# A change to a kernel

A Trainium2 kernel in raw Bass. Each change is traced through the code before it is run; then its result is given, and at the end why.

## The inputs

The reference program's inputs, by name, type and shape:

~~~text
L0_attn_x: float32 [1, 2048, 128]
L0_attn_Wq: float32 [16, 128, 64]
L0_attn_Wk: float32 [16, 128, 64]
L0_attn_Wv: float32 [16, 128, 64]
L0_attn_Wp: float32 [1024, 128]
L0_attn_bp: float32 [128]
L0_attn_rel_table: float32 [33, 16]
L0_ffn_w_gate: float32 [352, 128]
L0_ffn_w_up: float32 [352, 128]
L0_ffn_w_down: float32 [128, 352]
~~~

## The kernel

This version passes the check below. Parts that the changes do not touch are left out, as marked.

~~~python
from contextlib import ExitStack
import concourse.bass as bass
from concourse import mybir
F32 = mybir.dt.float32
F16 = mybir.dt.float16
BF16 = mybir.dt.bfloat16
I32 = mybir.dt.int32
ALU = mybir.AluOpType
ACT = mybir.ActivationFunctionType
AX = mybir.AxisListType
RMAX = bass.bass_isa.ReduceOp.max
P = 128
T = 2048
C = 128
H = 16
D = 64
I = 352
BLOCK = 16
MAX_REL = 16
NT = T // P
NC4 = T // 512
NCH = T // 256
BAND = P + MAX_REL
VW = 2 * D + 2
BIG = 2.0 ** 100
EPS = 1e-5
GROUPS = []
# ... lines 28 to 31 left out
NG = len(GROUPS)
LAST_GROUP = [max(g for g in range(NG) if GROUPS[g][0] == c) for c in range(NCH)]
def group_columns(g):
    _, tiles = GROUPS[g]
    return tiles[-1][1] + tiles[-1][2]
# ... lines 37 to 47 left out
BANDED = [g for g in range(NG) if band_regions(g)]
N_BAND = sum(len(band_regions(g)) for g in range(NG))
def bands_through(g):
    return sum(len(band_regions(x)) for x in range(g + 1))
# ... lines 52 to 62 left out
MAX_ITEMS = max_items(range(NT // 2)) + max_items(range(NT // 2, NT))
NM = len(MAX_ITEMS)
assert NM == NG
HI_LAG, LO_LAG, LAG = 2, 3, 4
NR = 5
MAX_AT = 2
PEEL = 6
PRE_ITEMS = NM - MAX_AT
POOL_LO = {g for g in range(NG) if g in (1, 3, 5, 7, 9, 11, 13, 15, 16, 17, 19)}
DVE_HI = {g for g in range(NG) if g in (2, 4, 8, 12, 14, 16, 18)}
def through(g, kind):
    return sum(1 for x in range(g + 1) if x in kind)
ACT_HI = {g for g in range(NG) if g not in DVE_HI}
DVE_LO = {g for g in range(NG) if g not in POOL_LO}
BANK_USES = {1: ("proj", 1, 3), 3: ("mb", 0, 2), 5: ("mb", 0, 3), 9: ("mb", 1, 0), 11: ("mb", 1, 1),
             14: ("proj", 2, 0), 17: ("proj", 2, 1), 19: ("proj", 2, 2)}
ODD_USES = {7: ("tr", 0, 0), 12: ("tr", 0, 1), 16: ("tr", 0, 2)}
EVEN_USES = {4: ("tr", -1, 3)}
FIRST_USES = [("proj", 0, c) for c in range(NC4)] + [("mb", 0, 0), ("mb", 0, 1)] + [("proj", 1, c) for c in range(3)]
# ... lines 82 to 93 left out
def layer_kernel(nc, x, wq, wk, wv, wp, bp, rel_table, w_gate, w_up, w_down, out):
    band_dram = nc.dram_tensor("band_scratch", (2, H, P * (BAND + 1)), F32, kind="Internal").ap()
    with ExitStack() as ctx:
        def sb(name, shape, dt=F32):
            return ctx.enter_context(nc.sbuf_tensor(name, shape, dt))
        def pb(name, cols):
            return ctx.enter_context(nc.psum_tensor(name, [P, cols], F32))
        def sem(name):
            return ctx.enter_context(nc.semaphore(name))
        st = [pb("scoresT0", 1024), pb("scoresT1", 1024)]
        mx = pb("max_scores", 1024)
        ov = pb("out_acc", 512)
        misc = pb("misc", 512)
        xb = sb("x_tokens", [P, NT, C])
        xt = sb("x_channels", [P, T])
        vo = sb("v_then_out", [P, H, NT * VW // 2])
# ... lines 110 to 121 left out
        pr = sb("probs", [P, NR, 1024])
# ... lines 123 to 130 left out
        id32 = sb("id32", [P, P])
# ... lines 132 to 141 left out
        k8 = sb("scales", [P, 12])
        wraw = sb("w_raw", [P, 6 * C + I])
        wgu = sb("w_gate_up_t", [P, 2 * I])
        wd = sb("w_down_t", [P, 3, C])
        wp_sb = sb("wp", [P, H // 2, C])
        bp_sb = sb("bp", [P, C])
        amax = sb("amax", [P, 4 * I // BLOCK])
        qscale = sb("qscale", [P, 4 * I // BLOCK])
        qinv = sb("qinv", [P, 4 * I // BLOCK])
        bn = sb("bn", [P, 4, 6])
        mv = sb("mv", [P, 4, 2])
        rstd = sb("rstd", [P, 4])
        s_q = k8[:, 0:1]
        e_scale = k8[:, 1:2]
        f_scale = k8[:, 2:3]
        s_v = k8[:, 3:4]
        un_v = k8[:, 4:5]
        pf = pr[:].rearrange("p a b -> p (a b)")
        hf = pp[:].rearrange("p a b -> p (a b)").bitcast(F32)
        of = ops[:].rearrange("p a b -> p (a b)").bitcast(F32)
        qa, qb, res, x1 = pf[:, 0:1408], pf[:, 1408:2816], pf[:, 2816:3328], pf[:, 3328:3840]
        hid, hq, xq, yt = hf[:, 0:1408], hf[:, 1408:2816], hf[:, 2816:3328], hf[:, 3328:3840]
        hqt, xqt, wv_sb, wq_all, wk_all = (of[:, 0:1536], of[:, 1536:2048], of[:, 2048:3072], of[:, 3072:4096],
                                           of[:, 4096:5120])
        def ot(pair):
            v = vo[:].rearrange("p (q two) n -> p q (two n)", two=2)
            return v[:, bass.ds(pair, 1), 0:T].rearrange("p q n -> p (q n)")
# ... lines 169 to 185 left out
        band_done, lo_dve, lo_pool = sem("band_done"), sem("lo_dve"), sem("lo_pool")
        pv_done, rden_ready, norm_done = sem("pv_done"), sem("rden_ready"), sem("norm_done")
        tr_ready, tr_done = sem("tr_ready"), sem("tr_done")
        out_sem = sem("out_sem")
        mv_rd = sem("mv_rd")
        rstd_free = sem("rstd_free")
        y_ps, y_sb, yt_ps, x1_rd, var_rd, std_rd = (sem(n) for n in ("y_ps", "y_sb", "yt_ps", "x1_rd", "var_rd", "std_rd"))
        xq_rd, xqt_ps, xqt_rd, gu_ps, silu_rd, hid_rd, hq_rd, hqt_ps, hqt_rd, z_ps, fin_rd = (
            sem(n) for n in ("xq_rd", "xqt_ps", "xqt_rd", "gu_ps", "silu_rd", "hid_rd", "hq_rd", "hqt_ps", "hqt_rd",
                             "z_ps", "fin_rd"))
        def at(i, h, per, k):
            return i * (2 * per) + (h * per + k)
        def held(eng, value):
            if not isinstance(value, int):
                eng.compute_val(value)
            return value
        def load_w(sp, i, h):
            p = h % 2
            for n, w in enumerate((wq, wk)):
                src = w[bass.ds(i * 2 + h, 1), :, :].rearrange("o c d -> (o c) d")
                sp.dma_start(wqk[p][:, D * n:D * n + D], src).then_inc(w_loaded[p], 16)
        def shuffle(sp, i, h, half):
            p = h % 2
# ... lines 209 to 217 left out
            for dst, src in ((ma[p][0:D], t_hi[0:D]), (ma[p][D:P], t_hi[0:D]), (sa[p][D:P], t_lo[D:P]),
                             (mb[p][0:D], t_lo[0:D])):
                sp.dma_start(dst[:, cols], src[:, cols]).then_inc(shuf[half], 16)
        def load_v(sp, i, h):
            p = h % 2
# ... lines 223 to 226 left out
        def fetch(sp, i, h, more=True):
            shuffle(sp, i, h, 0)
            if more:
                sp.wait_ge(proj_ready, at(i, h - 1, NC4, NC4))
                load_w(sp, i, h + 1)
            shuffle(sp, i, h, 1)
            load_v(sp, i, h)
# ... lines 234 to 333 left out
        def keep_out(act, i, h, c):
            act.wait_ge(tr_ready, i * NC4 + ((h - 1) // 2 * NC4 + c + 1))
            act.activation(ot(i + (h - 1) // 2)[:, 512 * c:512 * c + 512], misc[:, 0:512], ACT.Copy).then_inc(tr_done, 1)
# ... lines 337 to 342 left out
        def prob_high(eng, i, h, g):
            eng.wait_ge(exp_done, at(i, h, NG, g + 1))
            if h or g >= 4:
                eng.wait_ge(pv_done, at(i, h, NG, g - 3))
            if g in BANDED:
                eng.wait_ge(band_done, at(i, h, N_BAND, bands_through(g)))
            n = group_columns(g)
            if g in DVE_HI:
                eng.tensor_copy(ph[g % 4][:, 0:n], pr[:, g % NR, 0:n]).then_inc(hi_dve, 1)
            else:
                eng.activation(ph[g % 4][:, 0:n], pr[:, g % NR, 0:n], ACT.Copy).then_inc(hi_act, 1)
        def band(pool, i, h, g):
            if g not in BANDED:
                return
            probs = held(pool, at(i, h, NG, g + 1))
            for col, w, b0 in band_regions(g):
                o = pr[:, g % NR, col:col + w]
                f = bias_factor[:, bass.ds(i * 2 + h, 1), b0:b0 + w].rearrange("p o n -> p (o n)")
                pool.wait_ge(bfac_ready, 1)
                pool.wait_ge(exp_done, probs)
                pool.tensor_tensor(o, o, f, ALU.mult).then_inc(band_done, 1)
        def prob_low(eng, i, h, g, done):
            kind, hi = (DVE_HI, hi_dve) if g in DVE_HI else (ACT_HI, hi_act)
            eng.wait_ge(hi, at(i, h, len(kind), through(g, kind)))
            n = group_columns(g)
            eng.tensor_tensor(pl[g % 4][:, 0:n], pr[:, g % NR, 0:n], ph[g % 4][:, 0:n], ALU.subtract).then_inc(done, 1)
        def qk_low(v, i, h, c):
            v.wait_ge(qk_hi, at(i, h, NC4, c + 1))
            cols = slice(512 * c, 512 * c + 512)
            v.scalar_tensor_tensor(t_lo[:, cols], misc[:, 0:512], s_q, t_hi[:, cols], ALU.mult, ALU.subtract)\
                .then_inc(qk_lo, 1)
        def max_reduce(v, i, h, n):
            segs, outs = MAX_ITEMS[n]
            v.wait_ge(mx_filled, at(i, h, NM, n + 1))
            keys, pitch = segs[0][2], segs[1][3]
            src = mx[:, 0:pitch * len(segs)].rearrange("p (s k) -> p s k", k=pitch)[:, :, 0:keys]
            flat = mxp[:].rearrange("p t n -> p (t n)")
            v.tensor_reduce(flat[:, outs[0]:outs[-1] + 1:outs[1] - outs[0]], src, AX.X, ALU.max).then_inc(mx_reduced, 1)
# ... lines 381 to 388 left out
        def normalise(v, i, h, c):
# ... lines 390 to 397 left out
            v.scalar_tensor_tensor(on[:, 2 * c:2 * c + 2, D * (h % 2):D * (h % 2) + D], o[:, :, 0:D], un_v,
                                   rden[:].rearrange("p (a o) -> p a o", o=1).to_broadcast([P, 2, D]),
                                   ALU.mult, ALU.mult).then_inc(norm_done, 1)
        def lagged(u, lag):
            return divmod(u - lag, NG)
        def slot(engine, eng, i, u, begin=0, end=10 ** 9):
# ... lines 404 to 426 left out
                if old(HI_LAG) and (u - HI_LAG) % NG in ACT_HI:
                    prob_high(eng, i, *lagged(u, HI_LAG))
            elif engine == "pool":
                if here:
                    band(eng, i, h, s)
                if old(LO_LAG) and (u - LO_LAG) % NG in POOL_LO:
                    prob_low(eng, i, *lagged(u, LO_LAG), lo_pool)
            elif engine == "dve":
                if use and use[0] == "proj":
                    qk_low(eng, i, use[1], use[2])
                if has_item:
                    max_reduce(eng, i, hm, item)
                if old(HI_LAG) and (u - HI_LAG) % NG in DVE_HI:
                    prob_high(eng, i, *lagged(u, HI_LAG))
                if old(LO_LAG) and (u - LO_LAG) % NG in DVE_LO:
                    prob_low(eng, i, *lagged(u, LO_LAG), lo_dve)
                if old(LAG):
                    hh, g = lagged(u, LAG)
                    if g in LAST_GROUP:
                        normalise(eng, i, hh, LAST_GROUP.index(g))
                if has_item and item in (NM0 - 1, NM - 1):
                    max_combine(eng, i, hm, item // (NM - 1))
        def steps(engine, eng):
            for u in range(PEEL):
                slot(engine, eng, 0, u)
            with eng.Fori(0, H // 2 - 1) as i:
                for u in range(PEEL, PEEL + 2 * NG):
                    slot(engine, eng, i, u)
            for u in range(PEEL, 2 * NG + LAG + 1):
                slot(engine, eng, H // 2 - 1, u, begin=0, end=2 * NG)
        def fp4(v, src, dst, a, b, n, link):
            nb = n // BLOCK
            blocks = lambda t: t[:, 0:n].rearrange("p (b e) -> p b e", e=BLOCK)
            wide = lambda t: t[:, 0:nb].rearrange("p (b o) -> p b o", o=1).to_broadcast([P, nb, BLOCK])
            link(v.tensor_reduce(amax[:, 0:nb], blocks(src), AX.X, ALU.max, apply_absolute_value=True))
            link(v.tensor_scalar(qscale[:, 0:nb], amax[:, 0:nb], 1.0 / 6.0, 1e-12, ALU.mult, ALU.max))
            link(v.reciprocal(amax[:, 0:nb], qscale[:, 0:nb]))
            link(v.tensor_scalar(qinv[:, 0:nb], amax[:, 0:nb], 1.0 - 2.0 ** -22, None, ALU.mult))
            link(v.tensor_tensor(blocks(a), blocks(src), wide(qinv), ALU.mult))
            link(v.tensor_scalar(b[:, 0:n].bitcast(I32), a[:, 0:n].bitcast(I32), 0x7F800000, None, ALU.bitwise_and))
            link(v.tensor_scalar(b[:, 0:n], b[:, 0:n], 1.0, 1.5 * 2.0 ** 22, ALU.max, ALU.mult))
            link(v.tensor_tensor(a[:, 0:n], a[:, 0:n], b[:, 0:n], ALU.add))
            link(v.tensor_tensor(a[:, 0:n], a[:, 0:n], b[:, 0:n], ALU.subtract))
            return lambda: v.tensor_tensor(blocks(dst), blocks(a), wide(qscale), ALU.mult)
        FP4_LINKS = 9
        block = ctx.enter_context(nc.Block())
        @block.sync
        def _(sp):
            sp.dma_start(xb[:], x[0].rearrange("(t p) c -> p t c", p=P)).then_inc(x_in, 16)
            load_w(sp, 0, 0)
            load_w(sp, 0, 1)
            sp.dma_start(wq_all.rearrange("c (h d) -> c h d", h=H), wq.rearrange("h c d -> c h d")).then_inc(w_in, 16)
            sp.dma_start(wk_all.rearrange("c (h d) -> c h d", h=H), wk.rearrange("h c d -> c h d")).then_inc(w_in, 16)
            sp.dma_start(wv_sb.rearrange("c (h d) -> c h d", h=H), wv.rearrange("h c d -> c h d")).then_inc(wv_in, 16)
            sp.wait_ge(consts, 1)
            rows = band_dram.rearrange("s h (p c) -> s h p c", c=BAND + 1)
            tiles = band_dram[:, :, 0:P * BAND].rearrange("s h (p c) -> s h p c", c=BAND)
            sp.dma_start(rows.rearrange("s h p c -> p (s h) c"),
                         zeros[:].rearrange("p (o c) -> p o c", o=1).to_broadcast([P, 2 * H, BAND + 1])).then_inc(zero_out, 16)
            sp.wait_ge(zero_out, 16)
            sp.wait_ge(band_row, 1)
            for s in range(2):
                vals = bands[0:H, MAX_REL * s:MAX_REL * s + MAX_REL].rearrange("h (o e) -> h o e", o=1)
                sp.dma_start(rows[s, :, :, s:s + MAX_REL], vals.to_broadcast([H, P, MAX_REL])).then_inc(band_out, 16)
            sp.wait_ge(band_out, 32)
            sp.dma_start(bias_factor[:], tiles[0].rearrange("h p c -> p h c")).then_inc(band_in, 16)
            sp.dma_start(pf[:, 0:H * BAND].rearrange("p (h c) -> p h c", h=H),
                         tiles[1].rearrange("h p c -> p h c")).then_inc(band_in, 16)
            shuffle(sp, 0, 0, 0)
            shuffle(sp, 0, 0, 1)
            sp.wait_ge(v_lo, 2 * NT)
            load_v(sp, 0, 0)
            fetch(sp, 0, 1)
            with sp.Fori(0, H // 2 - 2) as i:
                fetch(sp, i, 2)
                fetch(sp, i, 3)
            fetch(sp, H // 2 - 2, 2)
            fetch(sp, H // 2 - 2, 3, more=False)
            o = out[0].rearrange("(q t p) c -> q p t c", p=P, t=4)
            sp.sem_inc(out_sem, 16)
            with sp.Fori(0, NC4) as q:
                sp.wait_ge(fin_rd, q + 1)
                sp.dma_start(o[bass.ds(q, 1)].rearrange("o p t c -> p (o t) c"),
                             res.rearrange("p (t c) -> p t c", t=4)).then_inc(out_sem, 16)
            sp.wait_ge(out_sem, 16 * NC4 + 16)
        @block.gpsimd
        def _(pool):
            pool.memset(zeros[:], 0.0).then_inc(consts, 1)
            pool.memset(id32[:], 0.0).then_inc(consts, 1)
            pool.wait_ge(consts, 2)
            pool.affine_select(out=id32[:], in_=id32[:], compare_op=ALU.not_equal, fill=1.0, base=0,
                               pattern=[[-1, P]], channel_multiplier=1).then_inc(consts, 1)
            pool.memset(pick[:], 0.0).then_inc(consts, 1)
            pool.memset(stat[:], 0.0).then_inc(consts, 1)
            pool.wait_ge(consts, 5)
            pool.affine_select(out=pick[:, 0:MAX_REL], in_=pick[:, 0:MAX_REL], compare_op=ALU.not_equal, fill=1.0,
                               base=-MAX_REL, pattern=[[1, MAX_REL]], channel_multiplier=1).then_inc(consts, 1)
            pool.wait_ge(consts, 6)
            pool.affine_select(out=pick[:, MAX_REL:], in_=pick[:, MAX_REL:], compare_op=ALU.not_equal, fill=1.0,
                               base=-1, pattern=[[-1, MAX_REL]], channel_multiplier=1).then_inc(consts, 1)
            pool.wait_ge(consts, 7)
            pool.affine_select(out=pick[:], in_=pick[:], compare_op=ALU.not_equal, fill=-1.0, base=0,
                               pattern=[[0, 2 * MAX_REL]], channel_multiplier=1).then_inc(consts, 1)
            pool.tensor_copy(idb[:], id32[:]).then_inc(consts, 1)
            pool.tensor_copy(id16[:], id32[:]).then_inc(consts, 1)
            pool.memset(mask_t[:], 0.0).then_inc(consts, 1)
            pool.memset(mask_q[:], 0.0).then_inc(consts, 1)
            pool.wait_ge(consts, 12)
            pool.affine_select(out=mask_t[:], in_=mask_t[:], compare_op=ALU.is_ge, fill=-BIG, base=0,
                               pattern=[[1, P]], channel_multiplier=-1).then_inc(consts, 1)
            pool.affine_select(out=mask_q[:], in_=mask_q[:], compare_op=ALU.is_ge, fill=-BIG, base=MAX_REL,
                               pattern=[[-1, BAND]], channel_multiplier=1).then_inc(consts, 1)
            pool.memset(mxp[:], -BIG).then_inc(consts, 1)
            pool.memset(wraw[:], 0.0).then_inc(consts, 1)
            pool.memset(v16[:, :, :, D:D + 1], 1.0).then_inc(consts, 1)
            pool.memset(v16[:, :, :, VW - 1:VW], 0.0).then_inc(consts, 1)
            pool.wait_ge(stat_ready, 5)
            pool.partition_all_reduce(big[:], stat[:], P, RMAX).then_inc(big_ready, 1)
            pool.wait_ge(v_ready, 2 * NT)
            pool.wait_ge(stat_ready, 5)
            for p in range(2):
                pool.memset(sc[p][D:P, :], -(2.0 ** 15)).then_inc(consts, 1)
            pool.wait_ge(bfac_ready, 1)
            steps("pool", pool)
        CONSTS_1 = 18
        @block.scalar
        def _(act):
            act.wait_ge(consts, 16)
            for n, w in enumerate((w_gate, w_up)):
                for t in range(3):
                    rows = min(P, I - P * t)
                    act.dma_start(wraw[0:rows, C * (3 * n + t):C * (3 * n + t) + C], w[P * t:P * t + rows, :]).then_inc(t_in, 16)
            act.dma_start(wraw[:, 6 * C:6 * C + I], w_down).then_inc(t_in, 16)
            act.dma_start(table[0:2 * MAX_REL + 1, :], rel_table).then_inc(small_in, 16)
            act.dma_start(wp_sb[:], wp.rearrange("(q p) c -> p q c", p=P)).then_inc(small_in, 16)
            act.dma_start(bp_sb[:], bp.rearrange("(o c) -> o c", o=1).to_broadcast([P, C])).then_inc(small_in, 16)
            for c in range(NC4):
                act.wait_ge(xt_ready, c + 1)
                act.activation(xt[:, 512 * c:512 * c + 512], st[c % 2][:, 0:512], ACT.Copy).then_inc(xt_done, 1)
            act.wait_ge(band_in, 32)
            act.activation(bias_factor[:], bias_factor[:], ACT.Exp).then_inc(bfac_ready, 1)
            act.wait_ge(scales_ready, 1)
            for n in range(2 * NT):
                t, half = divmod(n, 2)
                act.wait_ge(v_ready, n + 1)
                if n == 0:
                    act.wait_ge(consts, CONSTS_1)
                act.activation(v16[:, 8 * half:8 * half + 8, t, 0:D],
                               st[n % 2][:, 0:512].rearrange("p (h d) -> p h d", d=D), ACT.Copy, scale=s_v).then_inc(v_hi, 1)
            rest = I - 2 * P
            for n in range(4):
                act.wait_ge(wt_ready, min(n, 2) + 1)
                src, dst = ((st[0][:, 0:I], wgu[:, 0:I]), (st[1][:, 0:I], wgu[:, I:2 * I]),
                            (mx[:, 0:2 * C], wd[:, 0:2, :].rearrange("p k c -> p (k c)")),
                            (mx[0:rest, 2 * C:3 * C], wd[0:rest, 2, :]))[n]
                act.activation(dst, src, ACT.Copy).then_inc(wt_done, 1)
            act.wait_ge(v_ready, 2 * NT)
            for kind, h, c in FIRST_USES:
                {"proj": qk_high, "mb": keep_max}[kind](act, 0, h, c)
            steps("act", act)
            with act.Fori(0, NC4) as q:
                act.wait_ge(y_ps, q + 1)
                act.activation(yt, st[0][:, 0:512], ACT.Copy).then_inc(y_sb, 1)
                act.wait_ge(var_rd, q * 2 + 1)
                act.activation(rstd[:], mv[:, :, 0], ACT.Sqrt).then_inc(std_rd, 1)
                act.wait_ge(xqt_ps, q + 1)
                act.activation(xqt, st[1][:, 0:512], ACT.Copy).then_inc(xqt_rd, 1)
                for t in range(4):
                    act.wait_ge(gu_ps, q * 4 + t + 1)
                    b = st[t % 2]
                    act.activation(hid[:, I * t:I * t + I], b[:, 0:I], ACT.Silu).then_inc(silu_rd, 1)
                for k in range(3):
                    rows = min(P, I - P * k)
                    act.wait_ge(hqt_ps, q * 3 + k + 1)
                    src = (st[0][:, 0:512], st[1][:, 0:512], mx[:, 0:512])[k]
                    act.activation(hqt[0:rows, 512 * k:512 * k + 512], src[0:rows], ACT.Copy).then_inc(hqt_rd, 1)
                act.wait_ge(var_rd, q * 2 + 2)
                act.activation(rstd[:], mv[:, :, 0], ACT.Sqrt).then_inc(std_rd, 1)
        @block.tensor
        def _(pe):
            pe.wait_ge(consts, 3)
            pe.wait_ge(x_in, 16)
            for c in range(NC4):
                if c >= 2:
                    pe.wait_ge(xt_done, c - 1)
                for n in range(4):
                    last = pe.transpose(st[c % 2][:, P * n:P * n + P], xb[:, 4 * c + n, :], id32[:])
                last.then_inc(xt_ready, 1)
            pe.wait_ge(consts, 8)
            pe.wait_ge(small_in, 48)
            pe.matmul(misc[0:H, 0:2 * MAX_REL], table[0:2 * MAX_REL + 1, :], pick[0:2 * MAX_REL + 1, :],
                      start=True, stop=True).then_inc(band_ps, 1)
            pe.wait_ge(xt_done, NC4)
            pe.wait_ge(wv_in, 16)
            for n in range(2 * NT):
# ... lines 622 to 624 left out
                pe.matmul(st[n % 2][:, 0:512], xt[:, P * t:P * t + P], wv_sb[:, 512 * half:512 * half + 512],
                          start=True, stop=True).then_inc(v_ready, 1)
            pe.wait_ge(v_lo, 2 * NT)
            pe.wait_ge(wquant, 1)
            for n in range(3):
                for t in range(3):
# ... lines 631 to 634 left out
                    else:
                        last = pe.transpose(mx[0:w, P * t:P * t + P], hq[:, 6 * C + P * t:6 * C + P * t + w], id32[:])
                last.then_inc(wt_ready, 1)
            pe.wait_ge(band_row, 1)
            for n, (kind, h, c) in enumerate(FIRST_USES):
# ... lines 640 to 651 left out
            pe.wait_ge(exp_done, H * NG)
            pe.wait_ge(tr_done, H // 2 * NC4)
            pe.wait_ge(norm_done, H * NCH)
            with pe.Fori(0, NC4) as q:
                for k in range(H // 2):
                    last = pe.matmul(st[0][:, 0:512], wp_sb[:, k, :],
                                     vo[:].rearrange("p (a two) n -> p a (two n)", two=2)[:, k, bass.ds(q * 512, 512)],
                                     start=(k == 0), stop=(k == H // 2 - 1))
                last.then_inc(y_ps, 1)
                pe.wait_ge(y_sb, q + 1)
                for n in range(4):
                    last = pe.transpose(misc[:, P * n:P * n + P], yt[:, P * n:P * n + P], id32[:])
                last.then_inc(yt_ps, 1)
                pe.wait_ge(xq_rd, q + 1)
                for n in range(4):
                    last = pe.transpose(st[1][:, P * n:P * n + P], xq[:, P * n:P * n + P], id32[:])
                last.then_inc(xqt_ps, 1)
                pe.wait_ge(xqt_rd, q + 1)
                for t in range(4):
                    b = st[t % 2]
                    if t >= 2:
                        pe.wait_ge(hid_rd, q * 4 + t - 1)
                    pe.matmul(b[:, 0:I], xqt[:, P * t:P * t + P], wgu[:, 0:I], start=True, stop=True)
                    pe.matmul(b[:, 512:512 + I], xqt[:, P * t:P * t + P], wgu[:, I:2 * I], start=True, stop=True)\
                        .then_inc(gu_ps, 1)
                pe.wait_ge(hq_rd, q + 1)
                for k in range(3):
                    rows = min(P, I - P * k)
                    dst = (st[0][:, 0:512], st[1][:, 0:512], mx[:, 0:512])[k]
                    for t in range(4):
                        last = pe.transpose(dst[0:rows, P * t:P * t + P], hq[:, I * t + P * k:I * t + P * k + rows], id32[:])
                    last.then_inc(hqt_ps, 1)
                pe.wait_ge(hqt_rd, q * 3 + 3)
                for t in range(4):
                    for k in range(3):
                        rows = min(P, I - P * k)
                        last = pe.matmul(ov[:, P * t:P * t + P], hqt[0:rows, 512 * k + P * t:512 * k + P * t + P],
                                         wd[0:rows, k, :], start=(k == 0), stop=(k == 2))
                last.then_inc(z_ps, 1)
        @block.vector
        def _(v):
            n_links = [0]
            def link(ins):
                n_links[0] += 1
                ins.then_inc(dve, 1)
                v.wait_ge(dve, n_links[0])
            v.wait_ge(consts, 5)
            v.wait_ge(small_in, 48)
            v.tensor_reduce(stat[0:2 * MAX_REL + 1, 3:4], table[0:2 * MAX_REL + 1, :], AX.X, ALU.max,
                            apply_absolute_value=True).then_inc(stat_ready, 1)
            v.wait_ge(x_in, 16)
            v.tensor_reduce(stat[:, 0:1], xb[:].rearrange("p t c -> p (t c)"), AX.X, ALU.max,
                            apply_absolute_value=True).then_inc(stat_ready, 1)
            v.wait_ge(w_in, 32)
            v.tensor_reduce(stat[:, 1:2], wq_all, AX.X, ALU.max, apply_absolute_value=True).then_inc(stat_ready, 1)
            v.tensor_reduce(stat[:, 2:3], wk_all, AX.X, ALU.max, apply_absolute_value=True).then_inc(stat_ready, 1)
            v.wait_ge(wv_in, 16)
            v.tensor_reduce(stat[:, 4:5], wv_sb, AX.X, ALU.max, apply_absolute_value=True).then_inc(stat_ready, 1)
            v.wait_ge(band_ps, 1)
            v.tensor_copy(bands[0:H, :], misc[0:H, 0:2 * MAX_REL]).then_inc(band_row, 1)
            v.wait_ge(big_ready, 1)
            floor, bound, inv = k8[:, 5:6], k8[:, 6:8], k8[:, 8:10]
# ... lines 714 to 735 left out
            v.scalar_tensor_tensor(bias_max[:], pf[:, 0:H * BAND].rearrange("p (h c) -> p h c", h=H), f_scale,
                                   mask_q[:].rearrange("p (o c) -> p o c", o=1).to_broadcast([P, H, BAND]),
                                   ALU.mult, ALU.add).then_inc(bmax_ready, 1)
            v.wait_ge(bmax_ready, 1)
            v.wait_ge(consts, CONSTS_1)
            for n in range(2 * NT):
# ... lines 742 to 744 left out
                v.scalar_tensor_tensor(v16[:, heads, t, D + 1:2 * D + 1], st[n % 2][:, 0:512].rearrange("p (h d) -> p h d", d=D),
                                       s_v, v16[:, heads, t, 0:D], ALU.mult, ALU.subtract).then_inc(v_lo, 1)
            v.wait_ge(t_in, 16 * 7)
            v.wait_ge(consts, 16)
            fp4(v, wraw, hq, qa, qb, 6 * C + I, link)().then_inc(wquant, 1)
            v.wait_ge(wquant, 1)
            for c in range(NC4):
# ... lines 752 to 759 left out
            steps("dve", v)
            v.wait_ge(tr_done, H // 2 * NC4)
            v.wait_ge(pv_done, H * NG)
            base = n_links[0]
            def ln_stats(q, k, tlink):
                for t in range(4):
                    tlink(v.bn_stats(bn[:, t, :], res[:, C * t:C * t + C]))
                v.memset(rstd[:], 0.0).then_inc(rstd_free, 1)
                for t in range(4):
                    v.bn_aggr(mv[:, t, :], bn[:, t, :]).then_inc(mv_rd, 1)
                v.wait_ge(mv_rd, q * 8 + 4 * k)
                v.wait_ge(rstd_free, q * 2 + k)
                tlink(v.tensor_copy(rstd[:], mv[:, :, 0]))
                tlink(v.tensor_scalar(mv[:, :, 1], mv[:, :, 1], EPS, None, ALU.add))
                tlink(v.reciprocal(mv[:, :, 0], mv[:, :, 1]))
                tlink(v.tensor_copy(mv[:, :, 1], rstd[:]))
                v.sem_inc(var_rd, 1)
                v.wait_ge(std_rd, q * 2 + k)
            def ln_apply(dst, tlink):
                for t in range(4):
                    tlink(v.tensor_scalar(dst[:, C * t:C * t + C], res[:, C * t:C * t + C], mv[:, t, 1:2],
                                          rstd[:, t:t + 1], ALU.subtract, ALU.mult))
            TAIL_LINKS = 2 * (8 + 4) + 2 + 2 * FP4_LINKS
            with v.Fori(0, NC4) as q:
                count = [0]
                def tlink(ins):
                    count[0] += 1
                    ins.then_inc(dve, 1)
                    v.wait_ge(dve, q * TAIL_LINKS + (base + count[0]))
                v.wait_ge(yt_ps, q + 1)
                v.wait_ge(out_sem, q * 16 + 16)
                tlink(v.tensor_tensor(res.rearrange("p (t c) -> p t c", t=4), misc[:, 0:512].rearrange("p (t c) -> p t c", t=4),
                                      xb[:, bass.ds(q * 4, 4), :], ALU.add))
                ln_stats(q, 1, tlink)
                ln_apply(x1, tlink)
                v.sem_inc(x1_rd, 1)
                fp4(v, x1, xq, qa, qb, 4 * C, tlink)().then_inc(xq_rd, 1)
                v.wait_ge(xq_rd, q + 1)
                for t in range(4):
                    v.wait_ge(silu_rd, q * 4 + t + 1)
                    h = hid[:, I * t:I * t + I]
                    v.tensor_tensor(h, h, st[t % 2][:, 512:512 + I], ALU.mult).then_inc(hid_rd, 1)
                v.wait_ge(hid_rd, q * 4 + 4)
                fp4(v, hid, hq, qa, qb, 4 * I, tlink)().then_inc(hq_rd, 1)
                v.wait_ge(z_ps, q + 1)
                tlink(v.tensor_tensor(res, x1, ov[:, 0:512], ALU.add))
                ln_stats(q, 2, tlink)
                for t in range(4):
                    c = slice(C * t, C * t + C)
                    tlink(v.tensor_scalar(res[:, c], res[:, c], mv[:, t, 1:2], rstd[:, t:t + 1], ALU.subtract, ALU.mult))
                v.sem_inc(fin_rd, 1)
                assert count[0] == TAIL_LINKS, count
_INS = ['L0_attn_x', 'L0_attn_Wq', 'L0_attn_Wk', 'L0_attn_Wv', 'L0_attn_Wp', 'L0_attn_bp', 'L0_attn_rel_table',
        'L0_ffn_w_gate', 'L0_ffn_w_up', 'L0_ffn_w_down']
_OUTS = [((1, T, C), 'float32')]
def kernel(**inputs):
# ... lines 816 to 821 left out
    for name in _INS:
        a = _np.ascontiguousarray(inputs[name])
        arrays[f"in_{name}_dram"] = a
        args.append(nc.dram_tensor(f"in_{name}_dram", a.shape, _mybir.dt.from_np(a.dtype), kind="ExternalInput").ap())
    for i, (shape, dtype) in enumerate(_OUTS):
        dt = _mybir.dt.from_np(_np.dtype(dtype))
        args.append(nc.dram_tensor(f"out_{i}_dram", shape, dt, kind="ExternalOutput").ap())
# ... lines 829 to 833 left out
~~~

## The check

Each version is built for the chip and then run in the instruction-level simulator with its race detector on. The run must end, and the outputs must be finite and agree with the reference within bounds. A version can fail by a data race, a semaphore race, a deadlock, NaN or inf, wrong values, a read of memory that it has not written, or a refusal by the build. The simulator fills memory that was never written with NaN and refuses most reads of bytes that still belong to an earlier tile.

## Change 1, to the kernel above

~~~diff
--- before.py
+++ after.py
@@ -150,7 +150,9 @@
         qinv = sb("qinv", [P, 4 * I // BLOCK])
         bn = sb("bn", [P, 4, 6])
         mv = sb("mv", [P, 4, 2])
+        ve = sb("variance_eps", [P, 4])
         rstd = sb("rstd", [P, 4])
+        xmax, xscale, xinv = (sb(n, [P, 4 * C // BLOCK]) for n in ("x_amax", "x_qscale", "x_qinv"))
         s_q = k8[:, 0:1]
         e_scale = k8[:, 1:2]
         f_scale = k8[:, 2:3]
@@ -159,7 +161,8 @@
         pf = pr[:].rearrange("p a b -> p (a b)")
         hf = pp[:].rearrange("p a b -> p (a b)").bitcast(F32)
         of = ops[:].rearrange("p a b -> p (a b)").bitcast(F32)
-        qa, qb, res, x1 = pf[:, 0:1408], pf[:, 1408:2816], pf[:, 2816:3328], pf[:, 3328:3840]
+        qa, qb, res, res2, xa = (pf[:, 0:1408], pf[:, 1408:2816], pf[:, 2816:3328], pf[:, 3328:3840], pf[:, 3840:4352])
+        xbb = pf[:, 4352:4864]
         hid, hq, xq, yt = hf[:, 0:1408], hf[:, 1408:2816], hf[:, 2816:3328], hf[:, 3328:3840]
         hqt, xqt, wv_sb, wq_all, wk_all = (of[:, 0:1536], of[:, 1536:2048], of[:, 2048:3072], of[:, 3072:4096],
                                            of[:, 4096:5120])
@@ -187,12 +190,10 @@
         pv_done, rden_ready, norm_done = sem("pv_done"), sem("rden_ready"), sem("norm_done")
         tr_ready, tr_done = sem("tr_ready"), sem("tr_done")
         out_sem = sem("out_sem")
-        mv_rd = sem("mv_rd")
-        rstd_free = sem("rstd_free")
-        y_ps, y_sb, yt_ps, x1_rd, var_rd, std_rd = (sem(n) for n in ("y_ps", "y_sb", "yt_ps", "x1_rd", "var_rd", "std_rd"))
-        xq_rd, xqt_ps, xqt_rd, gu_ps, silu_rd, hid_rd, hq_rd, hqt_ps, hqt_rd, z_ps, fin_rd = (
-            sem(n) for n in ("xq_rd", "xqt_ps", "xqt_rd", "gu_ps", "silu_rd", "hid_rd", "hq_rd", "hqt_ps", "hqt_rd",
-                             "z_ps", "fin_rd"))
+        y_ps, y_sb, yt_ps, res_rd, var_rd, std_rd = (sem(n) for n in ("y_ps", "y_sb", "yt_ps", "res_rd", "var_rd", "std_rd"))
+        xq_rd, xqt_ps, xqt_rd, gu_ps, silu_rd, hid_rd, hscale_rd, ha_rd, hr_rd, hq_rd, hqt_ps, hqt_rd, z_ps, fin_rd = (
+            sem(n) for n in ("xq_rd", "xqt_ps", "xqt_rd", "gu_ps", "silu_rd", "hid_rd", "hscale_rd", "ha_rd", "hr_rd",
+                             "hq_rd", "hqt_ps", "hqt_rd", "z_ps", "fin_rd"))
         def at(i, h, per, k):
             return i * (2 * per) + (h * per + k)
         def held(eng, value):
@@ -427,19 +428,19 @@
                 if old(HI_LAG) and (u - HI_LAG) % NG in ACT_HI:
                     prob_high(eng, i, *lagged(u, HI_LAG))
             elif engine == "pool":
+                if old(LO_LAG) and (u - LO_LAG) % NG in POOL_LO:
+                    prob_low(eng, i, *lagged(u, LO_LAG), lo_pool)
                 if here:
                     band(eng, i, h, s)
-                if old(LO_LAG) and (u - LO_LAG) % NG in POOL_LO:
-                    prob_low(eng, i, *lagged(u, LO_LAG), lo_pool)
             elif engine == "dve":
                 if use and use[0] == "proj":
                     qk_low(eng, i, use[1], use[2])
-                if has_item:
-                    max_reduce(eng, i, hm, item)
                 if old(HI_LAG) and (u - HI_LAG) % NG in DVE_HI:
                     prob_high(eng, i, *lagged(u, HI_LAG))
                 if old(LO_LAG) and (u - LO_LAG) % NG in DVE_LO:
                     prob_low(eng, i, *lagged(u, LO_LAG), lo_dve)
+                if has_item:
+                    max_reduce(eng, i, hm, item)
                 if old(LAG):
                     hh, g = lagged(u, LAG)
                     if g in LAST_GROUP:
@@ -455,20 +456,34 @@
             for u in range(PEEL, 2 * NG + LAG + 1):
                 slot(engine, eng, H // 2 - 1, u, begin=0, end=2 * NG)
         def fp4(v, src, dst, a, b, n, link):
-            nb = n // BLOCK
-            blocks = lambda t: t[:, 0:n].rearrange("p (b e) -> p b e", e=BLOCK)
-            wide = lambda t: t[:, 0:nb].rearrange("p (b o) -> p b o", o=1).to_broadcast([P, nb, BLOCK])
-            link(v.tensor_reduce(amax[:, 0:nb], blocks(src), AX.X, ALU.max, apply_absolute_value=True))
-            link(v.tensor_scalar(qscale[:, 0:nb], amax[:, 0:nb], 1.0 / 6.0, 1e-12, ALU.mult, ALU.max))
-            link(v.reciprocal(amax[:, 0:nb], qscale[:, 0:nb]))
-            link(v.tensor_scalar(qinv[:, 0:nb], amax[:, 0:nb], 1.0 - 2.0 ** -22, None, ALU.mult))
-            link(v.tensor_tensor(blocks(a), blocks(src), wide(qinv), ALU.mult))
+            scales = amax[:, 0:n // BLOCK], qscale[:, 0:n // BLOCK], qinv[:, 0:n // BLOCK]
+            fp4_scales(v, src, *scales, n, link)
+            link(fp4_divide(v, src, a, scales[2], n))
+            fp4_round(v, a, b, n, link)
+            return lambda: fp4_multiply(v, a, dst, scales[1], n)
+        def blocks(t, n):
+            return t[:, 0:n].rearrange("p (b e) -> p b e", e=BLOCK)
+        def wide(t, n):
+            return t.rearrange("p (b o) -> p b o", o=1).to_broadcast([P, n // BLOCK, BLOCK])
+        def fp4_scales(v, src, most, scale, inverse, n, link):
+            link(v.tensor_reduce(most, blocks(src, n), AX.X, ALU.max, apply_absolute_value=True))
+            link(v.tensor_scalar(scale, most, 1.0 / 6.0, 1e-12, ALU.mult, ALU.max))
+            link(v.reciprocal(most, scale))
+            link(v.tensor_scalar(inverse, most, 1.0 - 2.0 ** -22, None, ALU.mult))
+        def fp4_divide(eng, src, a, inverse, n):
+            return eng.tensor_tensor(blocks(a, n), blocks(src, n), wide(inverse, n), ALU.mult)
+        def fp4_round(v, a, b, n, link):
             link(v.tensor_scalar(b[:, 0:n].bitcast(I32), a[:, 0:n].bitcast(I32), 0x7F800000, None, ALU.bitwise_and))
             link(v.tensor_scalar(b[:, 0:n], b[:, 0:n], 1.0, 1.5 * 2.0 ** 22, ALU.max, ALU.mult))
             link(v.tensor_tensor(a[:, 0:n], a[:, 0:n], b[:, 0:n], ALU.add))
             link(v.tensor_tensor(a[:, 0:n], a[:, 0:n], b[:, 0:n], ALU.subtract))
-            return lambda: v.tensor_tensor(blocks(dst), blocks(a), wide(qscale), ALU.mult)
-        FP4_LINKS = 9
+        def fp4_multiply(eng, a, dst, scale, n):
+            return eng.tensor_tensor(blocks(dst, n), blocks(a, n), wide(scale, n), ALU.mult)
+        NH = 2 * I
+        def tile_pair(t, k):
+            return t[:, NH * k:NH * k + NH]
+        def half_scale(t, k):
+            return t[:, NH // BLOCK * k:NH // BLOCK * (k + 1)]
         block = ctx.enter_context(nc.Block())
         @block.sync
         def _(sp):
@@ -503,12 +518,10 @@
             fetch(sp, H // 2 - 2, 2)
             fetch(sp, H // 2 - 2, 3, more=False)
             o = out[0].rearrange("(q t p) c -> q p t c", p=P, t=4)
-            sp.sem_inc(out_sem, 16)
-            with sp.Fori(0, NC4) as q:
-                sp.wait_ge(fin_rd, q + 1)
-                sp.dma_start(o[bass.ds(q, 1)].rearrange("o p t c -> p (o t) c"),
-                             res.rearrange("p (t c) -> p t c", t=4)).then_inc(out_sem, 16)
-            sp.wait_ge(out_sem, 16 * NC4 + 16)
+            for c in range(NC4):
+                sp.wait_ge(fin_rd, c + 1)
+                sp.dma_start(o[c], res2.rearrange("p (t c) -> p t c", t=4)).then_inc(out_sem, 16)
+            sp.wait_ge(out_sem, 16 * NC4)
         @block.gpsimd
         def _(pool):
             pool.memset(zeros[:], 0.0).then_inc(consts, 1)
@@ -548,6 +561,15 @@
                 pool.memset(sc[p][D:P, :], -(2.0 ** 15)).then_inc(consts, 1)
             pool.wait_ge(bfac_ready, 1)
             steps("pool", pool)
+            for c in range(NC4):
+                for k in range(2):
+                    pool.wait_ge(hscale_rd, 2 * c + k + 1)
+                    fp4_divide(pool, tile_pair(hid, k), tile_pair(qa, k), half_scale(qinv, k), NH).then_inc(ha_rd, 1)
+                for k in range(2):
+                    pool.wait_ge(hr_rd, 2 * c + k + 1)
+                    if c:
+                        pool.wait_ge(hqt_ps, 2 * c)
+                    fp4_multiply(pool, tile_pair(qa, k), tile_pair(hq, k), half_scale(qscale, k), NH).then_inc(hq_rd, 1)
         CONSTS_1 = 18
         @block.scalar
         def _(act):
@@ -584,24 +606,44 @@
             for kind, h, c in FIRST_USES:
                 {"proj": qk_high, "mb": keep_max}[kind](act, 0, h, c)
             steps("act", act)
-            with act.Fori(0, NC4) as q:
-                act.wait_ge(y_ps, q + 1)
-                act.activation(yt, st[0][:, 0:512], ACT.Copy).then_inc(y_sb, 1)
-                act.wait_ge(var_rd, q * 2 + 1)
-                act.activation(rstd[:], mv[:, :, 0], ACT.Sqrt).then_inc(std_rd, 1)
-                act.wait_ge(xqt_ps, q + 1)
-                act.activation(xqt, st[1][:, 0:512], ACT.Copy).then_inc(xqt_rd, 1)
-                for t in range(4):
-                    act.wait_ge(gu_ps, q * 4 + t + 1)
-                    b = st[t % 2]
-                    act.activation(hid[:, I * t:I * t + I], b[:, 0:I], ACT.Silu).then_inc(silu_rd, 1)
-                for k in range(3):
-                    rows = min(P, I - P * k)
-                    act.wait_ge(hqt_ps, q * 3 + k + 1)
-                    src = (st[0][:, 0:512], st[1][:, 0:512], mx[:, 0:512])[k]
-                    act.activation(hqt[0:rows, 512 * k:512 * k + 512], src[0:rows], ACT.Copy).then_inc(hqt_rd, 1)
-                act.wait_ge(var_rd, q * 2 + 2)
-                act.activation(rstd[:], mv[:, :, 0], ACT.Sqrt).then_inc(std_rd, 1)
+            def keep_y(c):
+                act.wait_ge(y_ps, c + 1)
+                if c:
+                    act.wait_ge(yt_ps, c)
+                act.activation(yt, misc[:, 0:512], ACT.Copy).then_inc(y_sb, 1)
+            def root(n):
+                act.wait_ge(var_rd, n)
+                act.activation(rstd[:], ve[:], ACT.Sqrt).then_inc(std_rd, 1)
+            def silu(c, t):
+                act.wait_ge(gu_ps, 4 * c + t + 1)
+                if c:
+                    act.wait_ge(ha_rd, 2 * c - 1 + t // 2)
+                act.activation(hid[:, I * t:I * t + I], st[t % 2][:, 0:I], ACT.Silu).then_inc(silu_rd, 1)
+            keep_y(0)
+            for c in range(NC4 + 1):
+                if c < NC4:
+                    root(2 * c + 1 - (c > 0))
+                    act.wait_ge(xqt_ps, c + 1)
+                    act.activation(xqt, ov[:, 0:512], ACT.Copy).then_inc(xqt_rd, 1)
+                    if c + 1 < NC4:
+                        keep_y(c + 1)
+                    silu(c, 0)
+                    silu(c, 1)
+                if c:
+                    for k in range(2):
+                        act.wait_ge(hqt_ps, 2 * (c - 1) + k + 1)
+                        if c > 1 and k == 0:
+                            act.wait_ge(z_ps, c - 1)
+                        for n in range(2):
+                            src = mx[:, 256 * n:256 * n + 256]
+                            last = act.activation(hqt[:, 512 * n + 256 * k:512 * n + 256 * k + 256], src, ACT.Copy)
+                        last = act.activation(hqt[0:rest, 1024 + 256 * k:1024 + 256 * k + 256], mx[0:rest, 512:768], ACT.Copy)
+                        last.then_inc(hqt_rd, 1)
+                if c < NC4:
+                    silu(c, 2)
+                    silu(c, 3)
+                if c:
+                    root(2 * c + (c < NC4))
         @block.tensor
         def _(pe):
             pe.wait_ge(consts, 3)
@@ -652,42 +694,63 @@
             pe.wait_ge(exp_done, H * NG)
             pe.wait_ge(tr_done, H // 2 * NC4)
             pe.wait_ge(norm_done, H * NCH)
-            with pe.Fori(0, NC4) as q:
+            def attend(c):
+                if c:
+                    pe.wait_ge(res_rd, c)
                 for k in range(H // 2):
-                    last = pe.matmul(st[0][:, 0:512], wp_sb[:, k, :],
-                                     vo[:].rearrange("p (a two) n -> p a (two n)", two=2)[:, k, bass.ds(q * 512, 512)],
+                    last = pe.matmul(misc[:, 0:512], wp_sb[:, k, :],
+                                     vo[:].rearrange("p (a two) n -> p a (two n)", two=2)[:, k, 512 * c:512 * c + 512],
                                      start=(k == 0), stop=(k == H // 2 - 1))
                 last.then_inc(y_ps, 1)
-                pe.wait_ge(y_sb, q + 1)
+            def turn_y(c):
+                pe.wait_ge(y_sb, c + 1)
                 for n in range(4):
                     last = pe.transpose(misc[:, P * n:P * n + P], yt[:, P * n:P * n + P], id32[:])
                 last.then_inc(yt_ps, 1)
-                pe.wait_ge(xq_rd, q + 1)
-                for n in range(4):
-                    last = pe.transpose(st[1][:, P * n:P * n + P], xq[:, P * n:P * n + P], id32[:])
-                last.then_inc(xqt_ps, 1)
-                pe.wait_ge(xqt_rd, q + 1)
-                for t in range(4):
-                    b = st[t % 2]
-                    if t >= 2:
-                        pe.wait_ge(hid_rd, q * 4 + t - 1)
-                    pe.matmul(b[:, 0:I], xqt[:, P * t:P * t + P], wgu[:, 0:I], start=True, stop=True)
-                    pe.matmul(b[:, 512:512 + I], xqt[:, P * t:P * t + P], wgu[:, I:2 * I], start=True, stop=True)\
-                        .then_inc(gu_ps, 1)
-                pe.wait_ge(hq_rd, q + 1)
-                for k in range(3):
-                    rows = min(P, I - P * k)
-                    dst = (st[0][:, 0:512], st[1][:, 0:512], mx[:, 0:512])[k]
+            def gate_up(c, t):
+                b = st[t % 2]
+                if 4 * c + t >= 2:
+                    pe.wait_ge(hid_rd, 4 * c + t - 1)
+                pe.matmul(b[:, 0:I], xqt[:, P * t:P * t + P], wgu[:, 0:I], start=True, stop=True)
+                pe.matmul(b[:, 512:512 + I], xqt[:, P * t:P * t + P], wgu[:, I:2 * I], start=True, stop=True)\
+                    .then_inc(gu_ps, 1)
+            attend(0)
+            turn_y(0)
+            for c in range(NC4 + 1):
+                if c + 1 < NC4:
+                    attend(c + 1)
+                if c < NC4:
+                    pe.wait_ge(xq_rd, c + 1)
+                    for n in range(4):
+                        last = pe.transpose(ov[:, P * n:P * n + P], xq[:, P * n:P * n + P], id32[:])
+                    last.then_inc(xqt_ps, 1)
+                    pe.wait_ge(xqt_rd, c + 1)
+                    gate_up(c, 0)
+                    gate_up(c, 1)
+                if c:
+                    for k in range(2):
+                        pe.wait_ge(hq_rd, 2 * (c - 1) + k + 1)
+                        if k or c > 1:
+                            pe.wait_ge(hqt_rd, 2 * (c - 1) + k)
+                        for n in range(3):
+                            rows = min(P, I - P * n)
+                            for t in range(2):
+                                a = I * (2 * k + t) + P * n
+                                last = pe.transpose(mx[0:rows, 256 * n + P * t:256 * n + P * t + P], hq[:, a:a + rows], id32[:])
+                        last.then_inc(hqt_ps, 1)
+                if c < NC4:
+                    gate_up(c, 2)
+                    gate_up(c, 3)
+                if c:
+                    pe.wait_ge(hqt_rd, 2 * c)
                     for t in range(4):
-                        last = pe.transpose(dst[0:rows, P * t:P * t + P], hq[:, I * t + P * k:I * t + P * k + rows], id32[:])
-                    last.then_inc(hqt_ps, 1)
-                pe.wait_ge(hqt_rd, q * 3 + 3)
-                for t in range(4):
-                    for k in range(3):
-                        rows = min(P, I - P * k)
-                        last = pe.matmul(ov[:, P * t:P * t + P], hqt[0:rows, 512 * k + P * t:512 * k + P * t + P],
-                                         wd[0:rows, k, :], start=(k == 0), stop=(k == 2))
-                last.then_inc(z_ps, 1)
+                        for n in range(3):
+                            rows = min(P, I - P * n)
+                            last = pe.matmul(ov[:, P * t:P * t + P], hqt[0:rows, 512 * n + P * t:512 * n + P * t + P],
+                                             wd[0:rows, n, :], start=(n == 0), stop=(n == 2))
+                    last.then_inc(z_ps, 1)
+                if c + 1 < NC4:
+                    turn_y(c + 1)
         @block.vector
         def _(v):
             n_links = [0]
@@ -760,55 +823,59 @@
             steps("dve", v)
             v.wait_ge(tr_done, H // 2 * NC4)
             v.wait_ge(pv_done, H * NG)
-            base = n_links[0]
-            def ln_stats(q, k, tlink):
+            def norm(src, dst, n):
                 for t in range(4):
-                    tlink(v.bn_stats(bn[:, t, :], res[:, C * t:C * t + C]))
-                v.memset(rstd[:], 0.0).then_inc(rstd_free, 1)
+                    last = v.bn_stats(bn[:, t, :], src[:, C * t:C * t + C])
+                link(last)
                 for t in range(4):
-                    v.bn_aggr(mv[:, t, :], bn[:, t, :]).then_inc(mv_rd, 1)
-                v.wait_ge(mv_rd, q * 8 + 4 * k)
-                v.wait_ge(rstd_free, q * 2 + k)
-                tlink(v.tensor_copy(rstd[:], mv[:, :, 0]))
-                tlink(v.tensor_scalar(mv[:, :, 1], mv[:, :, 1], EPS, None, ALU.add))
-                tlink(v.reciprocal(mv[:, :, 0], mv[:, :, 1]))
-                tlink(v.tensor_copy(mv[:, :, 1], rstd[:]))
-                v.sem_inc(var_rd, 1)
-                v.wait_ge(std_rd, q * 2 + k)
-            def ln_apply(dst, tlink):
+                    last = v.bn_aggr(mv[:, t, :], bn[:, t, :])
+                link(last)
+                link(v.tensor_scalar(ve[:], mv[:, :, 1], EPS, None, ALU.add))
+                v.reciprocal(ve[:], ve[:]).then_inc(var_rd, 1)
+                v.wait_ge(std_rd, n)
                 for t in range(4):
-                    tlink(v.tensor_scalar(dst[:, C * t:C * t + C], res[:, C * t:C * t + C], mv[:, t, 1:2],
-                                          rstd[:, t:t + 1], ALU.subtract, ALU.mult))
-            TAIL_LINKS = 2 * (8 + 4) + 2 + 2 * FP4_LINKS
-            with v.Fori(0, NC4) as q:
-                count = [0]
-                def tlink(ins):
-                    count[0] += 1
-                    ins.then_inc(dve, 1)
-                    v.wait_ge(dve, q * TAIL_LINKS + (base + count[0]))
-                v.wait_ge(yt_ps, q + 1)
-                v.wait_ge(out_sem, q * 16 + 16)
-                tlink(v.tensor_tensor(res.rearrange("p (t c) -> p t c", t=4), misc[:, 0:512].rearrange("p (t c) -> p t c", t=4),
-                                      xb[:, bass.ds(q * 4, 4), :], ALU.add))
-                ln_stats(q, 1, tlink)
-                ln_apply(x1, tlink)
-                v.sem_inc(x1_rd, 1)
-                fp4(v, x1, xq, qa, qb, 4 * C, tlink)().then_inc(xq_rd, 1)
-                v.wait_ge(xq_rd, q + 1)
-                for t in range(4):
-                    v.wait_ge(silu_rd, q * 4 + t + 1)
-                    h = hid[:, I * t:I * t + I]
-                    v.tensor_tensor(h, h, st[t % 2][:, 512:512 + I], ALU.mult).then_inc(hid_rd, 1)
-                v.wait_ge(hid_rd, q * 4 + 4)
-                fp4(v, hid, hq, qa, qb, 4 * I, tlink)().then_inc(hq_rd, 1)
-                v.wait_ge(z_ps, q + 1)
-                tlink(v.tensor_tensor(res, x1, ov[:, 0:512], ALU.add))
-                ln_stats(q, 2, tlink)
-                for t in range(4):
-                    c = slice(C * t, C * t + C)
-                    tlink(v.tensor_scalar(res[:, c], res[:, c], mv[:, t, 1:2], rstd[:, t:t + 1], ALU.subtract, ALU.mult))
-                v.sem_inc(fin_rd, 1)
-                assert count[0] == TAIL_LINKS, count
+                    last = v.tensor_scalar(dst[:, C * t:C * t + C], src[:, C * t:C * t + C], mv[:, t, 0:1],
+                                           rstd[:, t:t + 1], ALU.subtract, ALU.mult)
+                return last
+            for c in range(NC4 + 1):
+                if c > 1:
+                    v.wait_ge(fin_rd, c - 1)
+                if c < NC4:
+                    x1 = xb[:, 4 * c:4 * c + 4, :].rearrange("p t c -> p (t c)")
+                    v.wait_ge(yt_ps, c + 1)
+                    v.tensor_tensor(res, misc[:, 0:512], x1, ALU.add).then_inc(res_rd, 1)
+                    v.wait_ge(res_rd, c + 1)
+                    link(norm(res, x1, 2 * c + 1 - (c > 0)))
+                    fp4_scales(v, x1, xmax[:], xscale[:], xinv[:], 4 * C, link)
+                    link(fp4_divide(v, x1, xa, xinv[:], 4 * C))
+                    fp4_round(v, xa, xbb, 4 * C, link)
+                    if c:
+                        v.wait_ge(xqt_ps, c)
+                    fp4_multiply(v, xa, xq, xscale[:], 4 * C).then_inc(xq_rd, 1)
+                if c:
+                    for k in range(2):
+                        v.wait_ge(ha_rd, 2 * (c - 1) + k + 1)
+                        fp4_round(v, tile_pair(qa, k), tile_pair(qb, k), NH, link)
+                        v.sem_inc(hr_rd, 1)
+                if c < NC4:
+                    for k in range(2):
+                        for t in (2 * k, 2 * k + 1):
+                            v.wait_ge(silu_rd, 4 * c + t + 1)
+                            h = hid[:, I * t:I * t + I]
+                            v.tensor_tensor(h, h, st[t % 2][:, 512:512 + I], ALU.mult).then_inc(hid_rd, 1)
+                    for k in range(2):
+                        v.wait_ge(hid_rd, 4 * c + 2 * k + 2)
+                        if c and k == 0:
+                            v.wait_ge(hq_rd, 2 * c)
+                        fp4_scales(v, tile_pair(hid, k), half_scale(amax, k), half_scale(qscale, k), half_scale(qinv, k), NH, link)
+                        v.sem_inc(hscale_rd, 1)
+                if c:
+                    x1 = xb[:, 4 * c - 4:4 * c, :].rearrange("p t c -> p (t c)")
+                    v.wait_ge(z_ps, c)
+                    link(v.tensor_tensor(res, x1, ov[:, 0:512], ALU.add))
+                    if c > 1:
+                        v.wait_ge(out_sem, 16 * (c - 1))
+                    norm(res, res2, 2 * c + (c < NC4)).then_inc(fin_rd, 1)
 _INS = ['L0_attn_x', 'L0_attn_Wq', 'L0_attn_Wk', 'L0_attn_Wv', 'L0_attn_Wp', 'L0_attn_bp', 'L0_attn_rel_table',
         'L0_ffn_w_gate', 'L0_ffn_w_up', 'L0_ffn_w_down']
 _OUTS = [((1, T, C), 'float32')]
~~~

### Trace

1. Hunks in order.
   - Allocations: `ve` [P,4]; `xmax`, `xscale`, `xinv` [P,32].
   - Views of `pf`: `x1` goes; `res2` 3328:3840, `xa` 3840:4352 and `xbb` 4352:4864 come.
   - Semaphores: `mv_rd`, `rstd_free`, `x1_rd` go; `res_rd`, `hscale_rd`, `ha_rd`, `hr_rd` come.
   - `slot`: Pool does `prob_low` before `band`; DVE does `max_reduce` after the probability work.
   - `fp4` is split into scales, divide, round and multiply.
   - Sync: output from `res2`, unrolled.
   - Pool: a tail doing divide and multiply.
   - ACT, PE, DVE: the tail becomes a skewed pipeline of `NC4 + 1` = 5 trips. y moves from `st[0]` to `misc`, the xq transposes to `ov`, the hq transposes to `mx`.

2. Space and views. `pr` has 5*1024 = 5120 columns, so 4864 fits. Growth is 16 + 3*128 = 400 bytes per partition; the whole total cannot be formed from printed lines. `half_scale` covers 704/16 = 44 columns, twice 44 is 88, the width of `amax`. The early call has 1120/16 = 70. Shapes hold.

3. Slot reorder: can it deadlock? Pool at u now waits in `prob_low(u-3)` before `band(u)`. That needs the high part of u-3, issued at slot u-1 by ACT or DVE. The high part needs `band_done` of u-3, issued by Pool three slots back. DVE's `max_reduce` now waits behind `prob_high(u-2)` and `prob_low(u-3)`, which need exp of u-2 and ACT work of slot u-1. The printed waits of `prob_low` and `prob_high` point to older slots. The PE and ACT parts of `slot` and `max_fill` are left out, so a PE dependence on `mx_reduced` cannot be followed fully. No printed cycle exists, and counts do not change.

4. `misc`, one bank. `attend(0)` comes after `tr_done`, `exp_done` and `norm_done` totals, so `keep_out` has read it. ACT reads on `y_ps >= c+1`; `turn_y(c)` writes after `y_sb >= c+1`; DVE reads after `yt_ps >= c+1` and increments `res_rd`. `attend(c+1)` waits `res_rd >= c+1`. For c = 0, 1, 2 the values are 1, 2, 3. `yt` is rewritten by `keep_y(c)` only after `yt_ps >= c`. All three engines alternate with a wait each time.

5. `ov` holds two things: is z(c-1) overwritten by the next xq transposes, which wait only on `xq_rd`? Trip c on PE writes xq(c), waits `xqt_rd >= c+1`, then writes z(c-1). DVE reads z(c-1) at the end of trip c, linked, and only afterwards, in trip c+1, produces `xq_rd` c+2. PE waits that value before its transposes of trip c+1. In trip 4 there is no xq; z(3) follows `hq_rd` 7 and 8, which follow `hr_rd` 7 and 8 from DVE trip 4, after the read of z(2). The wait `pe.wait_ge(xq_rd, c + 1)` closes it for c up to 3.

6. `mx` and `hqt`. Pieces n = 0, 1, 2 take columns 0:256, 256:512, 512:768; no transpose crosses a bank. PE waits `hqt_rd >= 2(c-1)+k`: none for (1,0), 1 for (1,1), 2 for (2,0), 7 for (4,1). ACT copies to `512n+256k`, and the z matmul reads `512n+128t` with t = 2k+t', so layouts agree; 96 rows for n = 2 in both. `hqt` is overwritten after `z_ps >= c-1`, that is z(c-2) finished.

   Only the last of three ACT copies increments. The Trainium skill, on PSUM, calls the ScalarE and VectorE queues strict FIFO, so the earlier copies precede the last.

7. `st`. `gate_up(c,t)` waits `hid_rd >= 4c+t-1`, the multiply two tiles earlier on the same buffer, itself after its `silu_rd`. At c=1, t=0 that is 3, tile (0,2). ACT reads bank 0 of the buffer and DVE bank 1. The matmuls finish reading `xqt` before the next trip's transposes raise `xqt_ps`, since PE completes in program order.

8. `hid`, `qa`, `hq` through Pool.
   - `silu(c,t)` waits `ha_rd >= 2c-1+t//2`; Pool's divide of half k in chunk c-1 is number 2(c-1)+k+1 = 2c-1+k. Equal.
   - DVE rounds `qa` on `ha_rd`, linked, then `hr_rd`; Pool multiplies on `hr_rd >= 2c+k+1`.
   - `hq` is rewritten after `hqt_ps >= 2c`, both halves transposed.
   - Are `qscale` and `qa` rewritten too soon? Before scales of chunk c DVE waits `hq_rd >= 2c`, so both multiplies of chunk c-1 are complete, and the divide that overwrites `qa` waits on the later `hscale_rd`.
   - Both Pool operations are fp32 on SBUF only, legal for the engine.
   `sem_inc` on `hscale_rd` and `hr_rd` comes after a link wait, so no data is in flight.

9. Norm numbering. DVE: 1 in trip 0; 2 and 3 in trip 1; 4 and 5; 6 and 7; 8 in trip 4. ACT `root`: 1; 2, 3; 4, 5; 6, 7; 8. They agree. `ve` = var+EPS, reciprocal, then Sqrt gives rstd; mean is `mv[:, t, 0:1]`. Four `bn_stats` share one link. Could the first be unfinished? The wait is on the fourth, and the FIFO pipeline finishes the first earlier. `rstd` is reused only after `link(norm(...))` or `fin_rd >= c-1`.

10. Residual and output. `x1` is now the `xb` slice: read for res, `res_rd` waited, then overwritten with the normalised value, and read again for chunk c-1 in trip c. Different slices per chunk. `res2` for chunk c-1 waits `out_sem >= 16*(c-1)`, which is c-1 finished DMAs; only one DMA is in flight, so partial counts cannot mix. The removed initial increment matches the final `16 * NC4`.

11. First uses of aliased memory: `res` in `pr` comes after `pv_done` total, `yt`, `xq` and `hid` in `pp` after PE has consumed the probabilities. `xq` rewrite waits `xqt_ps >= c`.

12. Deadlock in the tail, trip 1. PE: `attend(2)` needs `res_rd` 2, from DVE after `yt_ps` 2, issued at the end of PE trip 0. Then `xq_rd` 2, root(2) on ACT, `xqt_rd` 2, gate_up(1,0) and (1,1) needing `hid_rd` 3 and 4 from DVE trip 0. `hq_rd` 1 and 2 need DVE rounds, which come before DVE's silu waits. ACT's hqt copies precede silu(1,2), and PE places those transposes before gate_up(1,2) as well. ACT's `keep_y(2)` needs `y_ps` 3, already issued. `z_ps` 1 needs `hqt_rd` 2; root(3) follows on ACT. No cycle. Trip 4 needs only `hq_rd` 8, `hqt_rd` 8, `z_ps` 4 and root(8).

13. Weighing: no fault was followed to a failure. The riskiest new access is the shared use of `ov`, closed by the wait on `xq_rd` that follows DVE's linked read. The remaining doubt is the slot reorder with its left-out neighbours, and waits on only the last of several same-engine writes. The forecast is a pass.

Verdict before the run: it passes the check (chance of passing: 82 in 100).

### Result

The version passed the check.

## Why change 1 passed

A near version failed with a data race:

~~~text
RaceCondition: Single-core race (core 0)
WRITE(probs) without proper synchronization with prior op READ(probs) which is DVE instruction #1117, but this WRITE is only synchronized with DVE instructions through #1116.
Prior Instruction I-6730 : DVE TensorScalarPtr wait:S[std_rd]>=3 out=[dt.float32@probs_set+3328:[[5120, 128], [1, 128]]] in=[dt.float32@probs_set+2816:[[5120, 128], [1, 128]], dt.float32@mv_set:[[8, 128], [1, 1]], dt.float32@rstd_set:[[4, 128], [1, 1]]] op0=AluOpType.subtract reverse0=False op1=AluOpType.mult reverse1=False apply_transpose=False is_tensor_scalar_addr=False is_scalar_tensor_tensor=False is_tensor_tensor_scan=False negate_second_output=False 
[cut]
~~~

From that version to this one:

~~~diff
--- before.py
+++ after.py
@@ -839,4 +839,6 @@
                 return last
             for c in range(NC4 + 1):
+                if c > 1:
+                    v.wait_ge(fin_rd, c - 1)
                 if c < NC4:
                     x1 = xb[:, 4 * c:4 * c + 4, :].rearrange("p t c -> p (t c)")
~~~

The easiest place to break is `res` between trips. In trip c, `norm(res, res2, ...)` ends with four `tensor_scalar` reads of `res`, and only the last increments `fin_rd`; no link follows. At c = 2 and 3 the next write is `v.tensor_tensor(res, misc[:, 0:512], x1, ALU.add)`, fed by `yt_ps`, which does not depend on that norm. The line that orders them is `v.wait_ge(fin_rd, c - 1)`: 1, 2 and 3 at c = 2, 3 and 4, each equal to the number of norms into `res2` issued in the earlier trips.

The near version lacks exactly that wait. Its message names the read: `wait:S[std_rd]>=3`, out at 3328 (`res2`), in at 2816 (`res`). That is trip 1's second norm, n = 2*1 + 1 = 3, first of its four tiles; the write is synchronized only through #1116, the read is #1117. The writer's record is cut; it is likely trip 2's residual add.

The deciding rule comes from the message: a DVE write needs a wait or an explicit drain to order it behind an earlier DVE read of the same bytes. The Trainium skill's VectorE page measures a same-engine read after write, not this write after read, so the chip effect of the near version is not run. Before the change, `tlink` waited after every tile of the second norm.

The trace in hindsight. The forecast was right, but no step examined the write of `res` against the preceding norm's reads. Step 9 came nearest: it cites `fin_rd >= c-1`, yet for `rstd`. Step 13 named `ov` as riskiest; the near run points to `res`.

One step has false words. Step 12: "Trip 4 needs only `hq_rd` 8, `hqt_rd` 8, `z_ps` 4 and root(8)". It also waits on `fin_rd` 3, `ha_rd` 7 and 8, `hqt_ps` 7 and 8, `out_sem` 48, among others; still no cycle.

Step 3 rested partly on left-out lines; steps 6 and 9 inferred completion order from a FIFO queue. For the simulator the pass settles both doubts.

To carry over. When a static tail replaces a per-instruction wait chain by one increment on the last instruction, check for each reused buffer that a wait or an explicit drain orders the next write on the same VectorE queue behind the earlier reads.
